# A change to a kernel

A Trainium2 kernel in Tile for eight cores. Each change is traced through the code before it is run; then its result is given, and at the end why.

## The inputs

From the reference program:

~~~python
kernel_name = 'mk_xattn_ffn_d2_seqx_r4_4a5bc8'
~~~

The reference program's inputs, by name, type and shape, before any split over the cores:

~~~text
x: bfloat16 [4, 512, 256]
ctx_1024: bfloat16 [4, 64, 256]
L0_xattn_tab_g: bfloat16 [256]
L0_xattn_tab_b: bfloat16 [256]
L0_xattn_vid_g: bfloat16 [256]
L0_xattn_vid_b: bfloat16 [256]
L0_xattn_Wq: bfloat16 [256, 768]
L0_xattn_Wk: bfloat16 [256, 768]
L0_xattn_Wv: bfloat16 [256, 768]
L0_xattn_q_g: bfloat16 [768]
L0_xattn_q_b: bfloat16 [768]
L0_xattn_k_g: bfloat16 [768]
L0_xattn_k_b: bfloat16 [768]
L0_xattn_Wo: bfloat16 [768, 256]
L0_xattn_bo: bfloat16 [256]
L0_ffn_w_gate: bfloat16 [1024, 256]
L0_ffn_w_up: bfloat16 [1024, 256]
L0_ffn_w_down: bfloat16 [256, 1024]
L1_xattn_W: bfloat16 [256, 512]
L1_xattn_b: bfloat16 [256]
L1_ffn_Wr: bfloat16 [256, 8]
L1_ffn_Wg: bfloat16 [8, 256, 512]
L1_ffn_Wu: bfloat16 [8, 256, 512]
L1_ffn_Wd: bfloat16 [8, 512, 256]
L1_ffn_Sg: bfloat16 [256, 512]
L1_ffn_Su: bfloat16 [256, 512]
L1_ffn_Sd: bfloat16 [512, 256]
~~~

## The kernel

This version passes the check below.

~~~python
from concourse import mybir
from concourse.masks import make_identity
F32 = mybir.dt.float32
BF = mybir.dt.bfloat16
FH = mybir.dt.float16
ALU = mybir.AluOpType
AF = mybir.ActivationFunctionType
AX = mybir.AxisListType
ET = mybir.EngineType
EPS = 1e-5
MAGIC = 12582912.0
P = 128
def input_shard_spec():
    return {
        "x": (("core_a", "core_b"), "hbm", None),
        "ctx_1024": (("core_a", "core_b"), None, None),
    }
def kernel(tc, ins, outs):
    nc = tc.nc
    out = outs[0]
    with (
        tc.sbuf_pool(name="cst", bufs=1) as cp,
        tc.sbuf_pool(name="at", bufs=1) as ap,
        tc.sbuf_pool(name="wk", bufs=2) as wp,
        tc.sbuf_pool(name="st", bufs=4) as sp,
        tc.psum_pool(name="ps", bufs=8) as pp,
    ):
        mine = cp.tile([P, 2, 256], BF, name="mine")
        with tc.manual_schedule(engines={ET.PE, ET.Activation, ET.DVE, ET.Pool, ET.SP}):
            body(tc, ins, cp, ap, wp, sp, pp, mine)
        every = cp.tile([P, 8, 2, 256], BF, name="every", tag="big")
        with tc.collective(replica_groups=[list(range(8))], shared_outs=[every[:]], sems=1) as cc:
            (recv,) = cc.sems
            cc.remote_dma_broadcast_einops(every[:], mine[:], remote_sem=recv, repeat="R p t f -> S p R t f")
            cc.wait_inc(recv, 16, acquire=[every[:]])
        nc.sync.dma_start(out=out[:, :, :].rearrange("b s d -> (b s) d").rearrange("(r t p) f -> p r t f", t=2, p=P), in_=every[:])
def body(tc, ins, cp, ap, wp, sp, pp, mine):
    nc = tc.nc
    V, S, G, PE, sy = nc.vector, nc.scalar, nc.gpsimd, nc.tensor, nc.sync
    x, ctxd = ins["x"], ins["ctx_1024"]
    def psf():
        return pp.tile([P, 512], F32, name="b", tag="b")
    def psb():
        return pp.tile([P, 1024], BF, name="bb", tag="b")
    def psh():
        return pp.tile([P, 1024], FH, name="bh", tag="b")
    def load(name, shape, ap_, eng, dt=BF):
        t = cp.tile(shape, dt, name=name)
        eng.dma_start(out=t[:], in_=ap_)
        return t
    def s1(name, w=1, bufs=None):
        return sp.tile([P, w], F32, name=name, bufs=bufs)
    xa = load("xa", [P, 2, 256], x[0, :, :].rearrange("(t p) f -> p t f", p=P), sy)
    xt_ = [xa[:, 0, :], xa[:, 1, :]]
    ctx = load("ctx", [64, 256], ctxd[0, :, :], S)
    vecs = cp.tile([32, 128], BF, name="vecs")
    idf = cp.tile([P, P], F32, name="idf")
    make_identity(nc, idf[:])
    vrow = {}
    r0 = 0
    for nm, n, eng in (("vid_g", 2, sy), ("vid_b", 2, sy), ("tab_g", 2, S), ("tab_b", 2, S), ("k_g", 6, G), ("k_b", 6, G), ("q_g", 6, G), ("q_b", 6, G)):
        eng.dma_start(out=vecs[r0:r0 + n, :], in_=ins["L0_xattn_" + nm][:].rearrange("(c p) -> c p", p=P))
        vrow[nm] = r0
        r0 += n
    S.preload_act_table_set("natural_log_exp_and_others")
    Wk = load("Wk", [P, 2, 768], ins["L0_xattn_Wk"][:, :].rearrange("(k p) n -> p k n", p=P), sy)
    Wq = load("Wq", [P, 2, 768], ins["L0_xattn_Wq"][:, :].rearrange("(k p) n -> p k n", p=P), sy)
    wgu = cp.tile([P, 16, 256], BF, name="wgu", tag="big")
    wraw = {"g": wgu[:, 0:8, :], "u": wgu[:, 8:16, :]}
    sy.dma_start(out=wraw["g"], in_=ins["L0_ffn_w_gate"][:, :].rearrange("(c p) n -> p c n", p=P))
    sy.dma_start(out=wraw["u"], in_=ins["L0_ffn_w_up"][:, :].rearrange("(c p) n -> p c n", p=P))
    Wv = load("Wv", [P, 2, 768], ins["L0_xattn_Wv"][:, :].rearrange("(k p) n -> p k n", p=P), sy)
    wraw["d"] = load("wd", [P, 2, 1024], ins["L0_ffn_w_down"][:, :].rearrange("(c p) n -> p c n", p=P), sy)[:]
    wflat = {n: w.rearrange("p a b -> p (a b)") for n, w in wraw.items()}
    Wo = load("Wo", [P, 6, 256], ins["L0_xattn_Wo"][:, :].rearrange("(c p) n -> p c n", p=P), sy)
    bo = load("bo", [1, 256], ins["L0_xattn_bo"][:].rearrange("(o n) -> o n", o=1), G)
    b1 = load("b1", [1, 256], ins["L1_xattn_b"][:].rearrange("(o n) -> o n", o=1), G)
    Wrb = load("Wrb", [P, 2, 8], ins["L1_ffn_Wr"][:, :].rearrange("(k p) n -> p k n", p=P), G)
    W1 = load("W1", [P, 2, 512], ins["L1_xattn_W"][:, :].rearrange("(c p) n -> p c n", p=P), sy)
    Eg, Eu, Ed = [], [], []
    srcs = [(ins["L1_ffn_Sg"][:, :], ins["L1_ffn_Su"][:, :], ins["L1_ffn_Sd"][:, :])]
    srcs += [(ins["L1_ffn_Wg"][e, :, :], ins["L1_ffn_Wu"][e, :, :], ins["L1_ffn_Wd"][e, :, :]) for e in range(8)]
    for i, (va, vb, vd_) in enumerate(srcs):
        Eg.append(load(f"Eg{i}", [P, 2, 512], va.rearrange("(k p) n -> p k n", p=P), sy))
        Eu.append(load(f"Eu{i}", [P, 2, 512], vb.rearrange("(k p) n -> p k n", p=P), sy))
        Ed.append(load(f"Ed{i}", [P, 4, 256], vd_.rearrange("(k p) n -> p k n", p=P), sy))
    def const_col(name, val):
        c = cp.tile([P, 1], F32, name=name)
        V.memset(c[:], val)
        return c
    c_eps2 = const_col("c_eps2", EPS * EPS)
    c_eps = const_col("c_eps", EPS)
    c_nmag = const_col("c_nmag", -MAGIC)
    mhalf = const_col("mhalf", -0.5)
    ones = cp.tile([P, P], BF, name="ones")
    V.memset(ones[:], 1.0)
    onesf = cp.tile([P, P], F32, name="onesf")
    V.memset(onesf[:], 1.0)
    inv64 = cp.tile([64, P], BF, name="inv64")
    V.memset(inv64[:], 1.0 / 64)
    kd = ap.tile([P, 6, 2, 64], F32, name="kd")
    V.memset(kd[:], 0.0)
    vdh = ap.tile([P, 6, 2, 64], FH, name="vdh")
    V.memset(vdh[:], 0.0)
    vdl = ap.tile([P, 6, 2, 64], FH, name="vdl")
    V.memset(vdl[:], 0.0)
    ident = cp.tile([P, P], BF, name="ident")
    V.tensor_copy(out=ident[:], in_=idf[:])
    identh = cp.tile([P, P], FH, name="identh")
    V.tensor_copy(out=identh[:], in_=idf[:])
    def stats(src, n):
        st = s1("bs", 6)
        V.bn_stats(out=st[:n, :], in_=src)
        mv = s1("mv", 2)
        V.bn_aggr(out=mv[:n, :], in_=st[:n, :])
        return mv
    def rstd_act(var, n, scale, biasc):
        l = s1("lnv")
        S.activation(l[:n, :], var, AF.Ln, bias=biasc[:n, :], scale=scale)
        r = s1("rst")
        S.activation(r[:n, :], l[:n, :], AF.Exp, scale=-0.5)
        return r
    def rstd_pow(var):
        v = s1("vpe")
        V.tensor_scalar(v[:], var, EPS, None, ALU.add)
        r = s1("rsp")
        G.tensor_tensor(out=r[:], in0=v[:], in1=mhalf[:], op=ALU.pow)
        return r
    mvx = [stats(xt_[0], P)]
    rx = [rstd_act(mvx[0][:, 1:2], P, 1.0 + EPS, c_eps2)]
    mvx.append(stats(xt_[1], P))
    rx.append(rstd_act(mvx[1][:, 1:2], P, 1.0 + EPS, c_eps2))
    mvc = stats(ctx[:, :], 64)
    rc = rstd_act(mvc[:64, 1:2], 64, 1.0, c_eps)
    pv = psb()
    PE.transpose(pv[:, 0:32], vecs[:, :], ident[:32, :32])
    xp = [psf(), psf()]
    for t in range(2):
        xn = wp.tile([P, 256], F32, name="xn", tag="xc")
        V.tensor_scalar(xn[:], xt_[t], mvx[t][:, 0:1], rx[t][:], ALU.subtract, ALU.mult)
        for k in range(2):
            PE.transpose(xp[k][:, t * P:(t + 1) * P], xn[:, k * P:(k + 1) * P], idf[:])
    cn = wp.tile([64, 256], F32, name="cn", tag="q1")
    V.tensor_scalar(cn[:], ctx[:], mvc[:64, 0:1], rc[:64, :], ALU.subtract, ALU.mult)
    pc = psf()
    for k in range(2):
        PE.transpose(pc[:, k * 64:(k + 1) * 64], cn[:, k * P:(k + 1) * P], idf[:64, :64])
    vc = cp.tile([P, 32], F32, name="vc")
    V.tensor_copy(out=vc[:], in_=pv[:, 0:32])
    kgs = cp.tile([P, 12], F32, name="kgs")
    V.tensor_scalar(kgs[:], vc[:, vrow["k_g"]:vrow["k_g"] + 12], 0.125, None, ALU.mult)
    qg0, qb0 = vrow["q_g"], vrow["q_b"]
    def col(nm, k):
        return vc[:, vrow[nm] + k:vrow[nm] + k + 1]
    c32 = ap.tile([P, 2, 64], F32, name="c32")
    ch = ap.tile([P, 2, 64], FH, name="ch")
    cl = ap.tile([P, 2, 64], FH, name="cl")
    for k in range(2):
        V.tensor_scalar(c32[:, k, :], pc[:, k * 64:(k + 1) * 64], col("tab_g", k), col("tab_b", k), ALU.mult, ALU.add)
    V.tensor_copy(out=ch[:], in_=c32[:])
    V.tensor_tensor(out=cl[:], in0=c32[:], in1=ch[:], op=ALU.subtract)
    y32 = ap.tile([P, 2, 256], F32, name="y32")
    yh = ap.tile([P, 2, 256], FH, name="yh")
    yl = ap.tile([P, 2, 256], FH, name="yl")
    for k in range(2):
        V.tensor_scalar(y32[:, k, :], xp[k][:, 0:256], col("vid_g", k), col("vid_b", k), ALU.mult, ALU.add)
        S.copy(yh[:, k, :], y32[:, k, :])
    kst = sp.tile([64, 2, 6], F32, name="kst")
    kps = []
    for h in range(2):
        p = psf()
        n = 0
        for k in range(2):
            for c_ in (ch, cl):
                PE.matmul(p[:64, 0:384], lhsT=c_[:, k, :], rhs=Wk[:, k, h * 384:(h + 1) * 384], start=(n == 0), stop=(n == 3))
                n += 1
        kps.append(p)
    V.tensor_tensor(out=yl[:], in0=y32[:], in1=yh[:], op=ALU.subtract)
    wqm = s1("wqm", 2, 1)
    Wqh = ap.tile([P, 2, 768], FH, name="Wqh")
    Wql = ap.tile([P, 2, 768], FH, name="Wql")
    junk = wp.tile([P, 1024], BF, name="junk", tag="hq")
    for k in range(2):
        S.activation(junk[:, 0:768], Wq[:, k, :], AF.Copy, scale=1.0 / 768, accum_out=wqm[:, k:k + 1])
    def wq_split(k):
        V.tensor_scalar(Wqh[:, k, :], Wq[:, k, :], wqm[:, k:k + 1], None, ALU.subtract)
        V.scalar_tensor_tensor(out=Wql[:, k, :], in0=Wq[:, k, :], scalar=wqm[:, k:k + 1], in1=Wqh[:, k, :], op0=ALU.subtract, op1=ALU.subtract)
    wq_split(0)
    qps = [psf() for _ in range(3)]
    def q_mm(k):
        for c in range(6):
            for n, (w_, y_) in enumerate(((Wqh, yh), (Wqh, yl), (Wql, yh))):
                PE.matmul(qps[c // 2][:, (c % 2) * 256:(c % 2) * 256 + 256], lhsT=w_[:, k, c * P:(c + 1) * P], rhs=y_[:, k, :], start=(k == 0 and n == 0 and c % 2 == 0), stop=(k == 1 and n == 2 and c % 2 == 1))
    for h in range(2):
        V.bn_stats(out=kst[:, h, :], in_=kps[h][:64, 0:384])
    kmv = sp.tile([64, 2], F32, name="kmv")
    V.bn_aggr(out=kmv[:], in_=kst[:].rearrange("p a b -> p (a b)"))
    rk = rstd_act(kmv[:, 1:2], 64, 1.0, c_eps)
    wq_split(1)
    asum = [s1(f"asum{i}", bufs=1) for i in range(3)]
    jw = wp.tile([P, 2048], BF, name="jw", tag="tb")
    S.activation(jw[:], wflat["g"], AF.Abs, accum_out=asum[0][:])
    kn = wp.tile([64, 768], F32, name="kn", tag="w4")
    for h in range(2):
        V.tensor_scalar(kn[:, h * 384:(h + 1) * 384], kps[h][:64, 0:384], kmv[:, 0:1], rk[:64, :], ALU.subtract, ALU.mult)
    q_mm(0)
    pk = psf()
    for c in range(6):
        PE.transpose(pk[:, c * 64:(c + 1) * 64], kn[:, c * P:(c + 1) * P], idf[:64, :64])
    q_mm(1)
    kT = wp.tile([P, 6, 64], F32, name="kT", tag="kT", bufs=1)
    V.tensor_tensor(out=kT[:], in0=pk[:, 0:384].rearrange("p (c j) -> p c j", c=6), in1=kgs[:, 0:6].unsqueeze(2).broadcast_to([P, 6, 64]), op=ALU.mult)
    V.tensor_tensor(out=kT[:], in0=kT[:], in1=kgs[:, 6:12].unsqueeze(2).broadcast_to([P, 6, 64]), op=ALU.add)
    for h in range(2):
        ps_ = slice(h * 64, (h + 1) * 64)
        V.tensor_tensor(out=kd[ps_, :, h, :], in0=kT[ps_, :, :], in1=vc[ps_, qg0:qg0 + 6].unsqueeze(2).broadcast_to([64, 6, 64]), op=ALU.mult)
    pvv = psf()
    for c in range(6):
        n = 0
        for k in range(2):
            for c_ in (ch, cl):
                PE.matmul(pvv[:, c * 64:(c + 1) * 64], lhsT=Wv[:, k, c * P:(c + 1) * P], rhs=c_[:, k, :], start=(n == 0), stop=(n == 3))
                n += 1
    qT = ap.tile([P, 6, 256], F32, name="qTa")
    qs = ap.tile([P, 6, 256], F32, name="qs")
    for i in range(3):
        sl = slice(i * 2, i * 2 + 2)
        S.copy(qT[:, sl, :], qps[i][:].rearrange("p (a b) -> p a b", a=2))
        S.activation(qs[:, sl, :], qps[i][:].rearrange("p (a b) -> p a b", a=2), AF.Square)
    v32 = ap.tile([P, 6, 64], F32, name="v32")
    S.copy(v32[:].rearrange("p c j -> p (c j)"), pvv[:, 0:384])
    for h in range(2):
        ps_ = slice(h * 64, (h + 1) * 64)
        G.tensor_copy(out=vdh[ps_, :, h, :], in_=v32[ps_, :, :])
        G.tensor_tensor(out=vdl[ps_, :, h, :], in0=v32[ps_, :, :], in1=vdh[ps_, :, h, :], op=ALU.subtract)
    Cb = ap.tile([P, 768], F32, name="Cb")
    pcb = [psf(), psf()]
    for c in range(6):
        for g_ in range(2):
            ps_ = slice(g_ * 64, (g_ + 1) * 64)
            PE.matmul(pcb[g_][:, c * 64:(c + 1) * 64], lhsT=vc[ps_, qb0 + c:qb0 + c + 1].broadcast_to([64, P]), rhs=kT[ps_, c, :], start=True, stop=True)
    for g_ in range(2):
        S.copy(Cb[:].rearrange("p (c g j) -> p c g j", c=6, g=2)[:, :, g_, :], pcb[g_][:, 0:384].rearrange("p (c j) -> p c j", c=6))
    rq = []
    for t in range(2):
        pq = psf()
        for c in range(6):
            PE.matmul(pq[:, 0:1], lhsT=qs[:, c, t * P:(t + 1) * P], rhs=onesf[:, 0:1], start=(c == 0), stop=(c == 5))
        rq.append(rstd_act(pq[:, 0:1], P, 1.0 / 768, c_eps))
    mw = [s1(f"mw{i}", bufs=1) for i in range(3)]
    rw = [s1(f"rw{i}", bufs=1) for i in range(3)]
    mw127 = s1("mw127", 3, 1)
    def wmean(i):
        pm = psf()
        PE.matmul(pm[:, 0:1], lhsT=onesf[:], rhs=asum[i][:], start=True, stop=True)
        V.tensor_scalar(mw[i][:], pm[:, 0:1], 1.0 / 262144, 1e-5, ALU.mult, ALU.max)
        V.reciprocal(out=rw[i][:], in_=mw[i][:])
        V.tensor_scalar(mw127[:, i:i + 1], mw[i][:], 1.0 / 127, None, ALU.mult)
    tbs = {}
    def tern(i, n):
        tb = wp.tile([P, 2048], BF, name="tb")
        for q in range(2):
            ta = wp.tile([P, 1024], F32, name="ta", bufs=1)
            G.tensor_scalar(ta[:], wflat[n][:, q * 1024:(q + 1) * 1024], rw[i][:], MAGIC, ALU.mult, ALU.add)
            S.activation(tb[:, q * 1024:(q + 1) * 1024], ta[:], AF.Sign, bias=c_nmag[:])
        tbs[n] = tb
    WT = {"d": cp.tile([P, 8, 256], BF, name="wTd"), "g": cp.tile([P, 2, 1024], BF, name="wTg"), "u": cp.tile([P, 2, 1024], BF, name="wTu")}
    def tern_T(n, q, eng):
        tb = tbs[n]
        p = psb()
        if n == "d":
            for i in range(4):
                for k in range(2):
                    c = q * 4 + i
                    PE.transpose(p[:, i * 256 + k * P:i * 256 + (k + 1) * P], tb[:, k * 1024 + c * P:k * 1024 + (c + 1) * P], ident[:])
            o = WT[n][:, q * 4:(q + 1) * 4, :].rearrange("p a b -> p (a b)")
        else:
            for c in range(8):
                PE.transpose(p[:, c * P:(c + 1) * P], tb[:, c * 256 + q * P:c * 256 + (q + 1) * P], ident[:])
            o = WT[n][:, q, :]
        if eng is V:
            V.tensor_copy(out=o, in_=p[:])
        else:
            S.copy(o, p[:])
    sims, mxs = [None, None], [None, None]
    def sim_mm(t):
        sim = wp.tile([P, 768], F32, name="sim", tag="w4")
        sims[t] = sim
        for h in range(2):
            p = psf()
            for i in range(3):
                c = h * 3 + i
                PE.matmul(p[:, i * P:(i + 1) * P], lhsT=qT[:, c, t * P:(t + 1) * P], rhs=kd[:, c, :, :].rearrange("p a b -> p (a b)"), start=True, stop=True)
            V.scalar_tensor_tensor(out=sim[:, h * 384:(h + 1) * 384], in0=p[:, 0:384], scalar=rq[t][:], in1=Cb[:, h * 384:(h + 1) * 384], op0=ALU.mult, op1=ALU.add)
    def h12(t):
        return sims[t][:].rearrange("p (h j) -> p h j", h=12)
    def sm_max(t):
        mx = s1("mx", 12)
        V.tensor_reduce(out=mx[:], in_=h12(t), axis=AX.X, op=ALU.max)
        V.tensor_tensor(out=h12(t), in0=h12(t), in1=mx[:].unsqueeze(2).broadcast_to([P, 12, 64]), op=ALU.subtract)
        S.activation(sims[t][:], sims[t][:], AF.Exp)
    def sm_norm(t):
        sm = s1("sm", 12)
        V.tensor_reduce(out=sm[:], in_=h12(t), axis=AX.X, op=ALU.add)
        rs = s1("rs", 12)
        V.reciprocal(out=rs[:], in_=sm[:])
        V.tensor_tensor(out=h12(t), in0=h12(t), in1=rs[:].unsqueeze(2).broadcast_to([P, 12, 64]), op=ALU.mult)
    VW = ap.tile([P, 6, 256], F32, name="VW")
    def vw():
        for cc in range(3):
            p = psf()
            for i in range(2):
                c = cc * 2 + i
                for n, v_ in enumerate((vdh, vdl)):
                    PE.matmul(p[:, i * 256:(i + 1) * 256], lhsT=v_[:, c, :, :].rearrange("p a b -> p (a b)"), rhs=Wo[:, c, :], start=(n == 0), stop=(n == 1))
            S.copy(VW[:, cc * 2:cc * 2 + 2, :], p[:].rearrange("p (a b) -> p a b", a=2))
    x1p = [None, None]
    def attn_out(t):
        AT = wp.tile([P, 768], F32, name="AT")
        for h in range(2):
            p = psf()
            for i in range(3):
                c = h * 3 + i
                PE.transpose(p[:, i * P:(i + 1) * P], sims[t][:, c * P:(c + 1) * P], idf[:])
            S.copy(AT[:, h * 384:(h + 1) * 384], p[:, 0:384])
        po = psf()
        PE.matmul(po[:, 0:256], lhsT=ident[:], rhs=xt_[t], start=True, stop=False)
        PE.matmul(po[:, 0:256], lhsT=ones[0:1, :], rhs=bo[:, :], start=False, stop=False)
        for c in range(6):
            PE.matmul(po[:, 0:256], lhsT=AT[:, c * P:(c + 1) * P], rhs=VW[:, c, :], start=False, stop=(c == 5))
        x1 = wp.tile([P, 256], F32, name="x1")
        S.copy(x1[:], po[:, 0:256])
        x1p[t] = x1
    F = [dict(), dict()]
    def f1(t):
        d, x1 = F[t], x1p[t]
        mv = stats(x1[:], P)
        r = rstd_pow(mv[:, 1:2])
        xc = wp.tile([P, 256], F32, name="xc")
        V.tensor_scalar(xc[:], x1[:], mv[:, 0:1], None, ALU.subtract)
        am = s1("am")
        V.tensor_reduce(out=am[:], in_=xc[:], axis=AX.X, op=ALU.max, apply_absolute_value=True)
        a = s1("a_")
        V.tensor_scalar(a[:], am[:], r[:], 1e-5, ALU.mult, ALU.max)
        ra = s1("ra")
        V.reciprocal(out=ra[:], in_=a[:])
        f = s1("f_")
        V.tensor_scalar(f[:], ra[:], r[:], 127.0, ALU.mult, ALU.mult)
        q1 = wp.tile([P, 256], F32, name="q1")
        V.tensor_scalar(q1[:], xc[:], f[:], MAGIC, ALU.mult, ALU.add)
        qq = wp.tile([P, 256], BF, name="qq")
        V.tensor_scalar(qq[:], q1[:], MAGIC, 127.0, ALU.subtract, ALU.min)
        sg = s1("sg", 2)
        V.tensor_scalar(sg[:], mw127[:, 0:2], a[:], None, ALU.mult)
        d["sg"] = sg
        p = psb()
        for k in range(2):
            PE.transpose(p[:, k * P:(k + 1) * P], qq[:, k * P:(k + 1) * P], ident[:])
        qTt = wp.tile([P, 256], BF, name="qT")
        S.copy(qTt[:], p[:, 0:256])
        d["qT"] = qTt
    def f2(t):
        d = F[t]
        hh = wp.tile([P, 1024], F32, name="hh", tag="w4")
        ah2 = s1("ah2", 2)
        d["hh"], d["ah2"] = hh, ah2
        sg = d["sg"]
        for h in range(2):
            pg, pu = psf(), psf()
            hs = slice(h * 512, (h + 1) * 512)
            for k in range(2):
                PE.matmul(pg[:], lhsT=d["qT"][:, k * P:(k + 1) * P], rhs=WT["g"][:, k, hs], start=(k == 0), stop=(k == 1))
            for k in range(2):
                PE.matmul(pu[:], lhsT=d["qT"][:, k * P:(k + 1) * P], rhs=WT["u"][:, k, hs], start=(k == 0), stop=(k == 1))
            gs = wp.tile([P, 512], F32, name="gs", tag="AT")
            S.activation(gs[:], pg[:], AF.Silu, scale=sg[:, 0:1])
            V.tensor_tensor(out=hh[:, hs], in0=gs[:], in1=pu[:], op=ALU.mult)
            V.tensor_reduce(out=ah2[:, h:h + 1], in_=hh[:, hs], axis=AX.X, op=ALU.max, apply_absolute_value=True)
    def f3(t):
        d = F[t]
        hh, ah2, sg = d["hh"], d["ah2"], d["sg"]
        ah = s1("ah")
        V.tensor_tensor(out=ah[:], in0=ah2[:, 0:1], in1=ah2[:, 1:2], op=ALU.max)
        V.tensor_scalar(ah[:], ah[:], sg[:, 1:2], 1e-5, ALU.mult, ALU.max)
        rh = s1("rh")
        V.reciprocal(out=rh[:], in_=ah[:])
        f2_ = s1("f2")
        V.tensor_scalar(f2_[:], rh[:], sg[:, 1:2], 127.0, ALU.mult, ALU.mult)
        sd = s1("sd")
        hq = wp.tile([P, 1024], BF, name="hq")
        hT = wp.tile([P, 1024], BF, name="hT")
        p = psb()
        for h in range(2):
            hs = slice(h * 512, (h + 1) * 512)
            V.tensor_scalar(hh[:, hs], hh[:, hs], f2_[:], MAGIC, ALU.mult, ALU.add)
            V.tensor_scalar(hq[:, hs], hh[:, hs], MAGIC, 127.0, ALU.subtract, ALU.min)
            for c in range(h * 4, h * 4 + 4):
                PE.transpose(p[:, c * P:(c + 1) * P], hq[:, c * P:(c + 1) * P], ident[:])
            S.copy(hT[:, hs], p[:, hs])
        V.tensor_scalar(sd[:], ah[:], mw127[:, 2:3], None, ALU.mult)
        d["hT"], d["sd"] = hT, sd
    def f4(t):
        d = F[t]
        pd = psf()
        for c in range(8):
            PE.matmul(pd[:, 0:256], lhsT=d["hT"][:, c * P:(c + 1) * P], rhs=WT["d"][:, c, :], start=(c == 0), stop=(c == 7))
        x2 = wp.tile([P, 256], F32, name="x2")
        V.scalar_tensor_tensor(out=x2[:], in0=pd[:, 0:256], scalar=d["sd"][:], in1=x1p[t][:], op0=ALU.mult, op1=ALU.add)
        d["x2"] = x2
    W1T = cp.tile([P, 2, 256], FH, name="W1T")
    W2T = cp.tile([P, 2, 256], BF, name="W2T")
    cst1 = cp.tile([P, 256], F32, name="cst1")
    Wr = cp.tile([P, 2, 8], F32, name="Wr")
    def w1_prep():
        w1m = s1("w1m", 2, 1)
        V.tensor_reduce(out=w1m[:], in_=W1[:, :, 0:256], axis=AX.X, op=ALU.add)
        V.tensor_scalar(w1m[:], w1m[:], 1.0 / 256, None, ALU.mult)
        W1c = cp.tile([P, 2, 256], FH, name="W1c")
        for e in range(2):
            V.tensor_scalar(W1c[:, e, :], W1[:, e, 0:256], w1m[:, e:e + 1], None, ALU.subtract)
        p1, p2 = psh(), psb()
        for k in range(2):
            for e in range(2):
                PE.transpose(p1[:, k * 256 + e * P:k * 256 + (e + 1) * P], W1c[:, e, k * P:(k + 1) * P], identh[:])
                PE.transpose(p2[:, k * 256 + e * P:k * 256 + (e + 1) * P], W1[:, e, 256 + k * P:256 + (k + 1) * P], ident[:])
        S.copy(W1T[:].rearrange("p a b -> p (a b)"), p1[:, 0:512])
        S.copy(W2T[:].rearrange("p a b -> p (a b)"), p2[:, 0:512])
        pcs = psf()
        for k in range(2):
            PE.matmul(pcs[:, k * P:(k + 1) * P], lhsT=ctx[:, k * P:(k + 1) * P], rhs=inv64[:, :], start=True, stop=True)
        cm = cp.tile([P, 2, P], FH, name="cm")
        S.copy(cm[:].rearrange("p a b -> p (a b)"), pcs[:, 0:256])
        pb = psf()
        PE.matmul(pb[:, 0:256], lhsT=ones[0:1, :], rhs=b1[:, :], start=True, stop=False)
        for k in range(2):
            PE.matmul(pb[:, 0:256], lhsT=cm[:, k, :], rhs=W2T[:, k, :], start=False, stop=(k == 1))
        S.copy(cst1[:], pb[:, 0:256])
        G.tensor_copy(out=Wr[:], in_=Wrb[:])
    def l1(t):
        d = F[t]
        x2 = d["x2"]
        x2b = wp.tile([P, 256], FH, name="x2b")
        S.copy(x2b[:], x2[:])
        mv = stats(x2[:], P)
        r = rstd_pow(mv[:, 1:2])
        x2c = wp.tile([P, 256], F32, name="x2c", tag="q1")
        G.tensor_tensor(out=x2c[:], in0=x2[:], in1=cst1[:], op=ALU.add)
        p = psh()
        for k in range(2):
            PE.transpose(p[:, k * P:(k + 1) * P], x2b[:, k * P:(k + 1) * P], identh[:])
        x2T = wp.tile([P, 256], FH, name="x2T")
        S.copy(x2T[:], p[:, 0:256])
        pl = psf()
        for k in range(2):
            PE.matmul(pl[:, 0:256], lhsT=x2T[:, k * P:(k + 1) * P], rhs=W1T[:, k, :], start=(k == 0), stop=(k == 1))
        x3 = wp.tile([P, 256], F32, name="x3")
        V.scalar_tensor_tensor(out=x3[:], in0=pl[:, 0:256], scalar=r[:], in1=x2c[:], op0=ALU.mult, op1=ALU.add)
        d["x3"] = x3
    def router_a(t):
        d = F[t]
        x3 = d["x3"]
        mv = stats(x3[:], P)
        r = rstd_pow(mv[:, 1:2])
        xm = wp.tile([P, 256], F32, name="xm", tag="xc")
        V.tensor_scalar(xm[:], x3[:], mv[:, 0:1], r[:], ALU.subtract, ALU.mult)
        p = psf()
        for k in range(2):
            PE.transpose(p[:, k * P:(k + 1) * P], xm[:, k * P:(k + 1) * P], idf[:])
        xT = wp.tile([P, 2, P], BF, name="xT")
        S.copy(xT[:].rearrange("p a b -> p (a b)"), p[:, 0:256])
        xTf = wp.tile([P, 2, P], F32, name="xTf")
        V.tensor_copy(out=xTf[:].rearrange("p a b -> p (a b)"), in_=p[:, 0:256])
        d["xT"], d["xTf"] = xT, xTf
    def router_b(t):
        d = F[t]
        pr = psf()
        for k in range(2):
            PE.matmul(pr[:, 0:8], lhsT=d["xTf"][:, k, :], rhs=Wr[:, k, :], start=(k == 0), stop=(k == 1))
        lg = s1("lg", 8)
        V.tensor_copy(out=lg[:], in_=pr[:, 0:8])
        m8 = s1("m8", 8)
        V.max(out=m8[:], in_=lg[:])
        nm = s1("nm")
        V.tensor_scalar(nm[:], m8[:, 0:1], m8[:, 1:2], -0.5, ALU.add, ALU.mult)
        th = s1("th", 8)
        S.activation(th[:], lg[:], AF.Tanh, bias=nm[:])
        mk = s1("mk", 8)
        V.tensor_scalar(mk[:], lg[:], m8[:, 1:2], 1.0 / (2.0 + 1e-20), ALU.is_ge, ALU.mult)
        w = s1("w_", 8)
        V.scalar_tensor_tensor(out=w[:], in0=th[:], scalar=1.0, in1=mk[:], op0=ALU.add, op1=ALU.mult)
        d["w"], d["acc"] = w, d["x3"]
    def gu(t, i):
        d = F[t]
        pg, pu = psf(), psf()
        for p, E in ((pg, Eg), (pu, Eu)):
            for m in range(4):
                for k in range(2):
                    PE.matmul(p[:, m * P:(m + 1) * P], lhsT=E[i][:, k, m * P:(m + 1) * P], rhs=d["xT"][:, k, :], start=(k == 0), stop=(k == 1))
        sg_ = wp.tile([P, 512], BF, name="sg_")
        S.activation(sg_[:], pg[:], AF.Silu)
        he = wp.tile([P, 512], BF, name="he")
        V.tensor_tensor(out=he[:], in0=sg_[:], in1=pu[:], op=ALU.mult)
        d["he"] = he
        return he
    def down(t, i, he):
        d = F[t]
        py = psf()
        for k in range(4):
            PE.matmul(py[:, 0:256], lhsT=he[:, k * P:(k + 1) * P], rhs=Ed[i][:, k, :], start=(k == 0), stop=(k == 3))
        if i == 8:
            V.scalar_tensor_tensor(out=mine[:, t, :], in0=py[:, 0:256], scalar=d["w"][:, 7:8], in1=d["acc"][:], op0=ALU.mult, op1=ALU.add)
            return
        na = wp.tile([P, 256], F32, name="acc", tag=f"acc{t}")
        if i == 0:
            V.tensor_tensor(out=na[:], in0=py[:, 0:256], in1=d["acc"][:], op=ALU.add)
        else:
            V.scalar_tensor_tensor(out=na[:], in0=py[:, 0:256], scalar=d["w"][:, i - 1:i], in1=d["acc"][:], op0=ALU.mult, op1=ALU.add)
        d["acc"] = na
    sim_mm(0)
    wmean(0)
    S.activation(jw[:], wflat["u"], AF.Abs, accum_out=asum[1][:])
    sm_max(0)
    sim_mm(1)
    wmean(1)
    tern(0, "g")
    vw()
    sm_norm(0)
    S.activation(jw[:], wflat["d"], AF.Abs, accum_out=asum[2][:])
    tern(1, "u")
    attn_out(0)
    sm_max(1)
    wmean(2)
    tern_T("g", 0, V)
    tern_T("g", 1, V)
    sm_norm(1)
    tern_T("u", 0, V)
    tern_T("u", 1, S)
    attn_out(1)
    tern(2, "d")
    f1(0)
    tern_T("d", 0, S)
    f2(0)
    tern_T("d", 1, V)
    f1(1)
    f3(0)
    f2(1)
    w1_prep()
    f4(0)
    l1(0)
    f3(1)
    router_a(0)
    f4(1)
    router_b(0)
    l1(1)
    hp = gu(0, 0)
    router_a(1)
    h2 = gu(0, 1)
    down(0, 0, hp)
    hp = h2
    router_b(1)
    for i in range(2, 9):
        h2 = gu(0, i)
        down(0, i - 1, hp)
        hp = h2
    h2 = gu(1, 0)
    down(0, 8, hp)
    hp = h2
    for i in range(1, 9):
        h2 = gu(1, i)
        down(1, i - 1, hp)
        hp = h2
    down(1, 8, hp)
~~~

## The check

Each version is built for the chip and then run in the instruction-level simulator with its race detector on. The run must end, and the outputs must be finite and agree with the reference within bounds. A version can fail by a data race, a semaphore race, a deadlock, NaN or inf, wrong values, a read of memory that it has not written, or a refusal by the build. The simulator fills memory that was never written with NaN and refuses most reads of bytes that still belong to an earlier tile. Tile gives a tile its slot at its first write; tiles of one tag take their slots in the order in which the code first writes them, while other ready work may be reordered; a deadlock over slots is found when the kernel is built.

## Change 1, to the kernel above

~~~diff
--- before.py
+++ after.py
@@ -53,26 +53,28 @@
     xa = load("xa", [P, 2, 256], x[0, :, :].rearrange("(t p) f -> p t f", p=P), sy)
     xt_ = [xa[:, 0, :], xa[:, 1, :]]
     ctx = load("ctx", [64, 256], ctxd[0, :, :], S)
-    vecs = cp.tile([32, 128], BF, name="vecs")
     idf = cp.tile([P, P], F32, name="idf")
     make_identity(nc, idf[:])
+    vecA = cp.tile([8, 128], BF, name="vecA")
+    vecB = cp.tile([24, 128], BF, name="vecB")
     vrow = {}
-    r0 = 0
-    for nm, n, eng in (("vid_g", 2, sy), ("vid_b", 2, sy), ("tab_g", 2, S), ("tab_b", 2, S), ("k_g", 6, G), ("k_b", 6, G), ("q_g", 6, G), ("q_b", 6, G)):
-        eng.dma_start(out=vecs[r0:r0 + n, :], in_=ins["L0_xattn_" + nm][:].rearrange("(c p) -> c p", p=P))
-        vrow[nm] = r0
-        r0 += n
+    for i, nm in enumerate(("vid_g", "vid_b", "tab_g", "tab_b")):
+        sy.dma_start(out=vecA[2 * i:2 * i + 2, :], in_=ins["L0_xattn_" + nm][:].rearrange("(c p) -> c p", p=P))
+        vrow[nm] = 2 * i
+    for i, nm in enumerate(("k_g", "k_b", "q_g", "q_b")):
+        G.dma_start(out=vecB[6 * i:6 * i + 6, :], in_=ins["L0_xattn_" + nm][:].rearrange("(c p) -> c p", p=P))
+        vrow[nm] = 8 + 6 * i
+    Wk = load("Wk", [P, 2, 768], ins["L0_xattn_Wk"][:, :].rearrange("(k p) n -> p k n", p=P), S)
+    Wq = load("Wq", [P, 2, 768], ins["L0_xattn_Wq"][:, :].rearrange("(k p) n -> p k n", p=P), S)
     S.preload_act_table_set("natural_log_exp_and_others")
-    Wk = load("Wk", [P, 2, 768], ins["L0_xattn_Wk"][:, :].rearrange("(k p) n -> p k n", p=P), sy)
-    Wq = load("Wq", [P, 2, 768], ins["L0_xattn_Wq"][:, :].rearrange("(k p) n -> p k n", p=P), sy)
+    Wv = load("Wv", [P, 2, 768], ins["L0_xattn_Wv"][:, :].rearrange("(k p) n -> p k n", p=P), sy)
     wgu = cp.tile([P, 16, 256], BF, name="wgu", tag="big")
     wraw = {"g": wgu[:, 0:8, :], "u": wgu[:, 8:16, :]}
     sy.dma_start(out=wraw["g"], in_=ins["L0_ffn_w_gate"][:, :].rearrange("(c p) n -> p c n", p=P))
     sy.dma_start(out=wraw["u"], in_=ins["L0_ffn_w_up"][:, :].rearrange("(c p) n -> p c n", p=P))
-    Wv = load("Wv", [P, 2, 768], ins["L0_xattn_Wv"][:, :].rearrange("(k p) n -> p k n", p=P), sy)
+    Wo = load("Wo", [P, 6, 256], ins["L0_xattn_Wo"][:, :].rearrange("(c p) n -> p c n", p=P), sy)
     wraw["d"] = load("wd", [P, 2, 1024], ins["L0_ffn_w_down"][:, :].rearrange("(c p) n -> p c n", p=P), sy)[:]
     wflat = {n: w.rearrange("p a b -> p (a b)") for n, w in wraw.items()}
-    Wo = load("Wo", [P, 6, 256], ins["L0_xattn_Wo"][:, :].rearrange("(c p) n -> p c n", p=P), sy)
     bo = load("bo", [1, 256], ins["L0_xattn_bo"][:].rearrange("(o n) -> o n", o=1), G)
     b1 = load("b1", [1, 256], ins["L1_xattn_b"][:].rearrange("(o n) -> o n", o=1), G)
     Wrb = load("Wrb", [P, 2, 8], ins["L1_ffn_Wr"][:, :].rearrange("(k p) n -> p k n", p=P), G)
@@ -88,12 +90,19 @@
         c = cp.tile([P, 1], F32, name=name)
         V.memset(c[:], val)
         return c
+    ones = cp.tile([P, P], BF, name="ones")
+    V.memset(ones[:], 1.0)
+    def warm(n):
+        p = psf()
+        for _ in range(n):
+            PE.matmul(p[:], lhsT=ones[:], rhs=ones[:, 0:1].broadcast_to([P, 512]), start=True, stop=True)
+    warm(10)
     c_eps2 = const_col("c_eps2", EPS * EPS)
     c_eps = const_col("c_eps", EPS)
     c_nmag = const_col("c_nmag", -MAGIC)
     mhalf = const_col("mhalf", -0.5)
-    ones = cp.tile([P, P], BF, name="ones")
-    V.memset(ones[:], 1.0)
+    onesh = cp.tile([P, 1], FH, name="onesh")
+    V.memset(onesh[:], 1.0)
     onesf = cp.tile([P, P], F32, name="onesf")
     V.memset(onesf[:], 1.0)
     inv64 = cp.tile([64, P], BF, name="inv64")
@@ -132,8 +141,6 @@
     rx.append(rstd_act(mvx[1][:, 1:2], P, 1.0 + EPS, c_eps2))
     mvc = stats(ctx[:, :], 64)
     rc = rstd_act(mvc[:64, 1:2], 64, 1.0, c_eps)
-    pv = psb()
-    PE.transpose(pv[:, 0:32], vecs[:, :], ident[:32, :32])
     xp = [psf(), psf()]
     for t in range(2):
         xn = wp.tile([P, 256], F32, name="xn", tag="xc")
@@ -146,12 +153,19 @@
     for k in range(2):
         PE.transpose(pc[:, k * 64:(k + 1) * 64], cn[:, k * P:(k + 1) * P], idf[:64, :64])
     vc = cp.tile([P, 32], F32, name="vc")
-    V.tensor_copy(out=vc[:], in_=pv[:, 0:32])
     kgs = cp.tile([P, 12], F32, name="kgs")
-    V.tensor_scalar(kgs[:], vc[:, vrow["k_g"]:vrow["k_g"] + 12], 0.125, None, ALU.mult)
+    pva = psb()
+    PE.transpose(pva[:, 0:8], vecA[:, :], ident[:8, :8])
+    V.tensor_copy(out=vc[:, 0:8], in_=pva[:, 0:8])
     qg0, qb0 = vrow["q_g"], vrow["q_b"]
     def col(nm, k):
         return vc[:, vrow[nm] + k:vrow[nm] + k + 1]
+    wqm = s1("wqm", 2, 1)
+    Wqh = ap.tile([P, 2, 768], FH, name="Wqh")
+    Wql = ap.tile([P, 2, 768], FH, name="Wql")
+    junk = wp.tile([P, 1024], BF, name="junk", tag="hq")
+    for k in range(2):
+        S.activation(junk[:, 0:768], Wq[:, k, :], AF.Copy, scale=1.0 / 768, accum_out=wqm[:, k:k + 1])
     c32 = ap.tile([P, 2, 64], F32, name="c32")
     ch = ap.tile([P, 2, 64], FH, name="ch")
     cl = ap.tile([P, 2, 64], FH, name="cl")
@@ -175,13 +189,14 @@
                 PE.matmul(p[:64, 0:384], lhsT=c_[:, k, :], rhs=Wk[:, k, h * 384:(h + 1) * 384], start=(n == 0), stop=(n == 3))
                 n += 1
         kps.append(p)
+    pvv = psf()
+    for c in range(6):
+        n = 0
+        for k in range(2):
+            for c_ in (ch, cl):
+                PE.matmul(pvv[:, c * 64:(c + 1) * 64], lhsT=Wv[:, k, c * P:(c + 1) * P], rhs=c_[:, k, :], start=(n == 0), stop=(n == 3))
+                n += 1
     V.tensor_tensor(out=yl[:], in0=y32[:], in1=yh[:], op=ALU.subtract)
-    wqm = s1("wqm", 2, 1)
-    Wqh = ap.tile([P, 2, 768], FH, name="Wqh")
-    Wql = ap.tile([P, 2, 768], FH, name="Wql")
-    junk = wp.tile([P, 1024], BF, name="junk", tag="hq")
-    for k in range(2):
-        S.activation(junk[:, 0:768], Wq[:, k, :], AF.Copy, scale=1.0 / 768, accum_out=wqm[:, k:k + 1])
     def wq_split(k):
         V.tensor_scalar(Wqh[:, k, :], Wq[:, k, :], wqm[:, k:k + 1], None, ALU.subtract)
         V.scalar_tensor_tensor(out=Wql[:, k, :], in0=Wq[:, k, :], scalar=wqm[:, k:k + 1], in1=Wqh[:, k, :], op0=ALU.subtract, op1=ALU.subtract)
@@ -191,15 +206,28 @@
         for c in range(6):
             for n, (w_, y_) in enumerate(((Wqh, yh), (Wqh, yl), (Wql, yh))):
                 PE.matmul(qps[c // 2][:, (c % 2) * 256:(c % 2) * 256 + 256], lhsT=w_[:, k, c * P:(c + 1) * P], rhs=y_[:, k, :], start=(k == 0 and n == 0 and c % 2 == 0), stop=(k == 1 and n == 2 and c % 2 == 1))
+    pvb = psb()
+    PE.transpose(pvb[:, 0:24], vecB[:, :], ident[:24, :24])
+    V.tensor_copy(out=vc[:, 8:32], in_=pvb[:, 0:24])
+    V.tensor_scalar(kgs[:], vc[:, 8:20], 0.125, None, ALU.mult)
     for h in range(2):
         V.bn_stats(out=kst[:, h, :], in_=kps[h][:64, 0:384])
     kmv = sp.tile([64, 2], F32, name="kmv")
     V.bn_aggr(out=kmv[:], in_=kst[:].rearrange("p a b -> p (a b)"))
     rk = rstd_act(kmv[:, 1:2], 64, 1.0, c_eps)
     wq_split(1)
-    asum = [s1(f"asum{i}", bufs=1) for i in range(3)]
-    jw = wp.tile([P, 2048], BF, name="jw", tag="tb")
-    S.activation(jw[:], wflat["g"], AF.Abs, accum_out=asum[0][:])
+    v32 = ap.tile([P, 6, 64], F32, name="v32")
+    S.copy(v32[:].rearrange("p c j -> p (c j)"), pvv[:, 0:384])
+    for h in range(2):
+        ps_ = slice(h * 64, (h + 1) * 64)
+        G.tensor_copy(out=vdh[ps_, :, h, :], in_=v32[ps_, :, :])
+        G.tensor_tensor(out=vdl[ps_, :, h, :], in0=v32[ps_, :, :], in1=vdh[ps_, :, h, :], op=ALU.subtract)
+    asum = [s1(f"asum{i}", 2, 1) for i in range(3)]
+    def abs_sum(i, n):
+        for q in range(2):
+            jw = wp.tile([P, 1024], BF, name="jw", tag="hq")
+            S.activation(jw[:], wflat[n][:, q * 1024:(q + 1) * 1024], AF.Abs, accum_out=asum[i][:, q:q + 1])
+    abs_sum(0, "g")
     kn = wp.tile([64, 768], F32, name="kn", tag="w4")
     for h in range(2):
         V.tensor_scalar(kn[:, h * 384:(h + 1) * 384], kps[h][:64, 0:384], kmv[:, 0:1], rk[:64, :], ALU.subtract, ALU.mult)
@@ -214,25 +242,18 @@
     for h in range(2):
         ps_ = slice(h * 64, (h + 1) * 64)
         V.tensor_tensor(out=kd[ps_, :, h, :], in0=kT[ps_, :, :], in1=vc[ps_, qg0:qg0 + 6].unsqueeze(2).broadcast_to([64, 6, 64]), op=ALU.mult)
-    pvv = psf()
-    for c in range(6):
-        n = 0
-        for k in range(2):
-            for c_ in (ch, cl):
-                PE.matmul(pvv[:, c * 64:(c + 1) * 64], lhsT=Wv[:, k, c * P:(c + 1) * P], rhs=c_[:, k, :], start=(n == 0), stop=(n == 3))
-                n += 1
     qT = ap.tile([P, 6, 256], F32, name="qTa")
-    qs = ap.tile([P, 6, 256], F32, name="qs")
+    qs = ap.tile([P, 6, 256], FH, name="qs")
     for i in range(3):
         sl = slice(i * 2, i * 2 + 2)
         S.copy(qT[:, sl, :], qps[i][:].rearrange("p (a b) -> p a b", a=2))
-        S.activation(qs[:, sl, :], qps[i][:].rearrange("p (a b) -> p a b", a=2), AF.Square)
-    v32 = ap.tile([P, 6, 64], F32, name="v32")
-    S.copy(v32[:].rearrange("p c j -> p (c j)"), pvv[:, 0:384])
-    for h in range(2):
-        ps_ = slice(h * 64, (h + 1) * 64)
-        G.tensor_copy(out=vdh[ps_, :, h, :], in_=v32[ps_, :, :])
-        G.tensor_tensor(out=vdl[ps_, :, h, :], in0=v32[ps_, :, :], in1=vdh[ps_, :, h, :], op=ALU.subtract)
+        S.activation(qs[:, sl, :], qps[i][:].rearrange("p (a b) -> p a b", a=2), AF.Square, scale=0.0625)
+    rq = []
+    def row_stat(t):
+        pq = psf()
+        for c in range(6):
+            PE.matmul(pq[:, 0:1], lhsT=qs[:, c, t * P:(t + 1) * P], rhs=onesh[:], start=(c == 0), stop=(c == 5))
+        rq.append(rstd_act(pq[:, 0:1], P, 256.0 / 768, c_eps))
     Cb = ap.tile([P, 768], F32, name="Cb")
     pcb = [psf(), psf()]
     for c in range(6):
@@ -241,21 +262,15 @@
             PE.matmul(pcb[g_][:, c * 64:(c + 1) * 64], lhsT=vc[ps_, qb0 + c:qb0 + c + 1].broadcast_to([64, P]), rhs=kT[ps_, c, :], start=True, stop=True)
     for g_ in range(2):
         S.copy(Cb[:].rearrange("p (c g j) -> p c g j", c=6, g=2)[:, :, g_, :], pcb[g_][:, 0:384].rearrange("p (c j) -> p c j", c=6))
-    rq = []
-    for t in range(2):
-        pq = psf()
-        for c in range(6):
-            PE.matmul(pq[:, 0:1], lhsT=qs[:, c, t * P:(t + 1) * P], rhs=onesf[:, 0:1], start=(c == 0), stop=(c == 5))
-        rq.append(rstd_act(pq[:, 0:1], P, 1.0 / 768, c_eps))
-    mw = [s1(f"mw{i}", bufs=1) for i in range(3)]
+    row_stat(0)
+    mwc = s1("mwc", 3, 1)
     rw = [s1(f"rw{i}", bufs=1) for i in range(3)]
-    mw127 = s1("mw127", 3, 1)
     def wmean(i):
         pm = psf()
-        PE.matmul(pm[:, 0:1], lhsT=onesf[:], rhs=asum[i][:], start=True, stop=True)
-        V.tensor_scalar(mw[i][:], pm[:, 0:1], 1.0 / 262144, 1e-5, ALU.mult, ALU.max)
-        V.reciprocal(out=rw[i][:], in_=mw[i][:])
-        V.tensor_scalar(mw127[:, i:i + 1], mw[i][:], 1.0 / 127, None, ALU.mult)
+        for q in range(2):
+            PE.matmul(pm[:, 0:1], lhsT=onesf[:], rhs=asum[i][:, q:q + 1], start=(q == 0), stop=(q == 1))
+        V.tensor_scalar(mwc[:, i:i + 1], pm[:, 0:1], 1.0 / 262144, 1e-5, ALU.mult, ALU.max)
+        V.reciprocal(out=rw[i][:], in_=mwc[:, i:i + 1])
     tbs = {}
     def tern(i, n):
         tb = wp.tile([P, 2048], BF, name="tb")
@@ -335,23 +350,25 @@
     def f1(t):
         d, x1 = F[t], x1p[t]
         mv = stats(x1[:], P)
-        r = rstd_pow(mv[:, 1:2])
         xc = wp.tile([P, 256], F32, name="xc")
         V.tensor_scalar(xc[:], x1[:], mv[:, 0:1], None, ALU.subtract)
+        r = rstd_pow(mv[:, 1:2])
         am = s1("am")
         V.tensor_reduce(out=am[:], in_=xc[:], axis=AX.X, op=ALU.max, apply_absolute_value=True)
         a = s1("a_")
-        V.tensor_scalar(a[:], am[:], r[:], 1e-5, ALU.mult, ALU.max)
-        ra = s1("ra")
-        V.reciprocal(out=ra[:], in_=a[:])
+        V.tensor_scalar(a[:], am[:], 1.0 / 127, 1e-5 * EPS ** 0.5 / 127, ALU.mult, ALU.max)
         f = s1("f_")
-        V.tensor_scalar(f[:], ra[:], r[:], 127.0, ALU.mult, ALU.mult)
+        V.reciprocal(out=f[:], in_=a[:])
         q1 = wp.tile([P, 256], F32, name="q1")
         V.tensor_scalar(q1[:], xc[:], f[:], MAGIC, ALU.mult, ALU.add)
         qq = wp.tile([P, 256], BF, name="qq")
         V.tensor_scalar(qq[:], q1[:], MAGIC, 127.0, ALU.subtract, ALU.min)
         sg = s1("sg", 2)
-        V.tensor_scalar(sg[:], mw127[:, 0:2], a[:], None, ALU.mult)
+        V.tensor_scalar(sg[:], mwc[:, 0:2], a[:], r[:], ALU.mult, ALU.mult)
+        fl = s1("fl")
+        V.reciprocal(out=fl[:], in_=sg[:, 1:2])
+        V.tensor_scalar(fl[:], fl[:], 1e-5 / 127, None, ALU.mult)
+        d["fl"] = fl
         d["sg"] = sg
         p = psb()
         for k in range(2):
@@ -380,12 +397,10 @@
         d = F[t]
         hh, ah2, sg = d["hh"], d["ah2"], d["sg"]
         ah = s1("ah")
-        V.tensor_tensor(out=ah[:], in0=ah2[:, 0:1], in1=ah2[:, 1:2], op=ALU.max)
-        V.tensor_scalar(ah[:], ah[:], sg[:, 1:2], 1e-5, ALU.mult, ALU.max)
-        rh = s1("rh")
-        V.reciprocal(out=rh[:], in_=ah[:])
+        V.tensor_scalar(ah[:], ah2[:, 0:1], ah2[:, 1:2], 1.0 / 127, ALU.max, ALU.mult)
+        V.tensor_tensor(out=ah[:], in0=ah[:], in1=d["fl"][:], op=ALU.max)
         f2_ = s1("f2")
-        V.tensor_scalar(f2_[:], rh[:], sg[:, 1:2], 127.0, ALU.mult, ALU.mult)
+        V.reciprocal(out=f2_[:], in_=ah[:])
         sd = s1("sd")
         hq = wp.tile([P, 1024], BF, name="hq")
         hT = wp.tile([P, 1024], BF, name="hT")
@@ -397,7 +412,7 @@
             for c in range(h * 4, h * 4 + 4):
                 PE.transpose(p[:, c * P:(c + 1) * P], hq[:, c * P:(c + 1) * P], ident[:])
             S.copy(hT[:, hs], p[:, hs])
-        V.tensor_scalar(sd[:], ah[:], mw127[:, 2:3], None, ALU.mult)
+        V.tensor_scalar(sd[:], ah[:], sg[:, 1:2], mwc[:, 2:3], ALU.mult, ALU.mult)
         d["hT"], d["sd"] = hT, sd
     def f4(t):
         d = F[t]
@@ -441,10 +456,10 @@
         x2 = d["x2"]
         x2b = wp.tile([P, 256], FH, name="x2b")
         S.copy(x2b[:], x2[:])
+        x2c = wp.tile([P, 256], F32, name="x2c", tag="q1")
+        G.tensor_tensor(out=x2c[:], in0=x2[:], in1=cst1[:], op=ALU.add)
         mv = stats(x2[:], P)
         r = rstd_pow(mv[:, 1:2])
-        x2c = wp.tile([P, 256], F32, name="x2c", tag="q1")
-        G.tensor_tensor(out=x2c[:], in0=x2[:], in1=cst1[:], op=ALU.add)
         p = psh()
         for k in range(2):
             PE.transpose(p[:, k * P:(k + 1) * P], x2b[:, k * P:(k + 1) * P], identh[:])
@@ -517,34 +532,36 @@
             V.scalar_tensor_tensor(out=na[:], in0=py[:, 0:256], scalar=d["w"][:, i - 1:i], in1=d["acc"][:], op0=ALU.mult, op1=ALU.add)
         d["acc"] = na
     sim_mm(0)
+    row_stat(1)
+    sim_mm(1)
+    abs_sum(1, "u")
+    sm_max(0)
     wmean(0)
-    S.activation(jw[:], wflat["u"], AF.Abs, accum_out=asum[1][:])
-    sm_max(0)
-    sim_mm(1)
+    vw()
+    tern(0, "g")
+    sm_norm(0)
     wmean(1)
-    tern(0, "g")
-    vw()
-    sm_norm(0)
-    S.activation(jw[:], wflat["d"], AF.Abs, accum_out=asum[2][:])
+    sm_max(1)
     tern(1, "u")
     attn_out(0)
-    sm_max(1)
-    wmean(2)
+    w1_prep()
+    sm_norm(1)
+    abs_sum(2, "d")
     tern_T("g", 0, V)
     tern_T("g", 1, V)
-    sm_norm(1)
+    wmean(2)
+    f1(0)
+    tern(2, "d")
+    attn_out(1)
     tern_T("u", 0, V)
     tern_T("u", 1, S)
-    attn_out(1)
-    tern(2, "d")
-    f1(0)
+    S.preload_act_table_set("silu_and_others")
+    f2(0)
+    f1(1)
     tern_T("d", 0, S)
-    f2(0)
     tern_T("d", 1, V)
-    f1(1)
     f3(0)
     f2(1)
-    w1_prep()
     f4(0)
     l1(0)
     f3(1)
~~~

### Trace

1. The hunks, in order.
 - `vecs` becomes `vecA` [8,128] and `vecB` [24,128]. `Wk` and `Wq` move to S, and `Wv` and `Wo` move earlier on sy.
 - `ones` is set earlier. `warm(10)` writes one tile of PSUM tag "b", and `onesh` FH is new.
 - `pv` splits into `pva` and `pvb`. The `wqm` block and `pvv` move up.
 - `abs_sum` uses tag "hq" in halves and `asum` becomes [P,2]. The `v32`/`vdh`/`vdl` block moves up.
 - `qs` becomes FH with scale 0.0625, and `row_stat` replaces the `rq` loop.
 - `mw` and `mw127` become `mwc`. The algebra of f1 and f3 changes, and `fl` is new.
 - In l1 the `x2c` add moves before `stats`.
 - The tail is reordered, with a new `preload_act_table_set("silu_and_others")`.

2. Vector rows. `vecA[2*i:2*i+2]` gives rows 0, 2, 4, 6 and ends at 8. `vecB[6*i:6*i+6]` gives 0, 6, 12, 18 and ends at 24. The `vrow` values are 0, 2, 4, 6, 8, 14, 20, 26, the same columns as before. The transposes use `ident[:8, :8]` and `ident[:24, :24]`, which match 8 and 24 partitions. The outputs are bf16 with even counts starting at column 0, so the Trainium skill's rule that a 2-byte PE transpose writes pairs of slots leaves every element at its own address.

3. Is a column of `vc` read before it is written? `c32` and `y32` read only columns 0 to 7, after `V.tensor_copy(out=vc[:, 0:8], ...)`. Columns 8 to 31 are written before `V.tensor_scalar(kgs[:], vc[:, 8:20], ...)`, and `kT`, `kd` and `pcb` come after that. `ident` is copied before both transposes.

4. `warm`: `ones` is memset just above it. The operands are bf16 and the output is 512 fp32, exactly one bank, with `start=True, stop=True` each time. Nothing reads the tile; its last access is a PE matmul, after which its slot can be released.

5. PSUM slots, by first write: warm 1, xp 2-3, pc 4, pva 5, kps 6-7, pvv 8. The next is `pvb`, since `qps` is first written later in `q_mm(0)`; it can take the slot of warm. `qps` needs three and `pk` one: xp0, xp1, pc and pva are free, their readers being `y32`, `c32` and the first `vc` copy. Then `pcb` takes two and `pq` one: `kn` has read kps, `v32` has read pvv, and both lines precede. At `pvb`, kps0, kps1, pvv and pvb are live; `qps` adds three, giving at most 7 of 8. No line needs a slot whose last reader comes later in the text.

6. The later tail. `w1_prep` now follows `attn_out(0)`. It takes p1, p2, pcs and pb, each drained by an S copy in the same function. Everything from `attn_out(0)` before it is drained by its own S copies. `cst1`, `W1T` and `Wr` are written well before `l1(0)`.

7. Tag "hq" has two slots: junk, six jw tiles, then hq(0) and hq(1). jw is written by S only, with no reader, so each slot frees on the S instruction. Tag "tb" now holds only g, u and d. The d tile reuses the slot of g, and `tern(2, "d")` follows both `tern_T("g", ...)` calls, whose PE transposes are its last readers. Could S wait at Sign on a transpose that needs S? The g transposes come from g's own tile, written earlier on S, and both drain on V. There is no cycle.

8. Tag "w4": kn, sim0, sim1, hh(0), hh(1). sim1 needs kn, last read by the `pk` transposes. hh(0) needs sim0, read in `attn_out(0)`. hh(1) needs sim1, read in `attn_out(1)`, which precedes `f2(0)`. Tag "rst" with 4: rx0, rx1, rc, rk, then rq0 on rx0 and rq1 on rx1, both consumed by `xn`. `row_stat(1)` precedes `sim_mm(1)`, so `rq[1]` exists.

9. `row_stat`: the square of 0.0625·q is q²/256, and `256.0 / 768` restores q²/768, with eps unchanged. FH against FH suits the matmul, with the sum in fp32 PSUM. Could fp16 harm it? Overflow would need |q| near 4096. Each term has relative rounding near 2^-11, which averages over 768 terms to about 1e-5 in the statistic. The kernel already passes `x2b` through FH, a coarser step. q of order 1 gives 0.004, above the subnormal range.

10. f1 algebra. Before: f = 127·r/a with a = am·r, so 127/am; sg = mw·am·r/127. Now: a = am/127, f = 1/a = 127/am, sg = mwc·a·r. They are equal. The floors differ only for degenerate rows, and the new one is positive. All scalars are fp32 [P,1] columns or immediates.

11. f3 algebra. Before: f2 = 127/max|hh| and sd = max|hh|·sg1·mw2/127. Now: ah = max|hh|/127, floored by fl = 1e-5/(127·sg1), f2 = 1/ah, sd = ah·sg1·mwc2. They are equal, floor included. `fl` is written in f1 and held in `d["fl"]`. Could sg1 be 0? Both mwc (at least 1e-5) and a are floored above 0, and r is positive.

12. `wmean`: two fp32 matmuls accumulate the two `asum` columns with start at q=0 and stop at q=1. The three calls follow their `abs_sum`. `mwc[:, 0:2]` is read in `f1(0)`, after wmean(0) and wmean(1); `mwc[:, 2:3]` in f3, after wmean(2).

13. Moved `pvv`: it needs `Wv`, `ch` and `cl`, all earlier. Each c runs its four matmuls before the next start clears the bank's bits, so finished sums keep their data. `vdh`/`vdl` need the memsets, issued far above. Each GpSimd pair works on the same partitions, so the Trainium skill's warning about a read of another core's partitions does not apply. `kn` still follows `rk`. `sm_norm(1)` precedes `attn_out(1)`, and `vw()` precedes `attn_out(0)`.

14. The table preload. Ln and Exp uses (rstd_act, sm_max) and the last Sign come before it; afterwards come Silu, copies and Tanh. The Trainium skill says the compiler back end puts a load before every activation that needs one. Whether the builder knows the name "silu_and_others" is not printed; the listed sets are examples, so nothing here shows a refusal.

15. Space: `qs` falls by 3072 bytes per partition; `vecA`/`vecB` add 256, and `fl`, `onesh` and `asum` add little. The total shrinks.

16. Weighing: no step leaves a fault. The riskiest new access is the reuse of the "tb" slot by `tern(2, "d")`, closed by both `tern_T("g", ...)` calls standing before it. What remains is the unseen table name and the fp16 statistic. The forecast is that the version should pass.

Verdict before the run: it passes the check (chance of passing: 84 in 100).

### Result

The version passed the check.

## Why change 1 passed

A near version deadlocked:

~~~text
concourse.bass_interp.DeadlockException: Deadlock detected!
Tile every_1515 (needed by I-1517, InstRemoteDMABroadcastHostgenTriggerAnt from kernel.py::32) is waiting for a slot of tag 'big' of pool 'cst' (bufs=1); all of that tag's slots are held by wgu_138.
Tile ta_558 (needed by I-559, InstTensorScalarPtr from kernel.py::275) is waiting for a slot of tag 'ta' (without tag= or offset=, a tile's tag is its name) of pool 'wk' (bufs=1); all of that tag's slots are held by ta_555.
[cut]
~~~

From that version to this one:

~~~diff
--- before.py
+++ after.py
@@ -223,7 +223,10 @@
         G.tensor_copy(out=vdh[ps_, :, h, :], in_=v32[ps_, :, :])
         G.tensor_tensor(out=vdl[ps_, :, h, :], in0=v32[ps_, :, :], in1=vdh[ps_, :, h, :], op=ALU.subtract)
-    asum = [s1(f"asum{i}", bufs=1) for i in range(3)]
-    jw = wp.tile([P, 2048], BF, name="jw", tag="tb")
-    S.activation(jw[:], wflat["g"], AF.Abs, accum_out=asum[0][:])
+    asum = [s1(f"asum{i}", 2, 1) for i in range(3)]
+    def abs_sum(i, n):
+        for q in range(2):
+            jw = wp.tile([P, 1024], BF, name="jw", tag="hq")
+            S.activation(jw[:], wflat[n][:, q * 1024:(q + 1) * 1024], AF.Abs, accum_out=asum[i][:, q:q + 1])
+    abs_sum(0, "g")
     kn = wp.tile([64, 768], F32, name="kn", tag="w4")
     for h in range(2):
@@ -265,5 +268,6 @@
     def wmean(i):
         pm = psf()
-        PE.matmul(pm[:, 0:1], lhsT=onesf[:], rhs=asum[i][:], start=True, stop=True)
+        for q in range(2):
+            PE.matmul(pm[:, 0:1], lhsT=onesf[:], rhs=asum[i][:, q:q + 1], start=(q == 0), stop=(q == 1))
         V.tensor_scalar(mwc[:, i:i + 1], pm[:, 0:1], 1.0 / 262144, 1e-5, ALU.mult, ALU.max)
         V.reciprocal(out=rw[i][:], in_=mwc[:, i:i + 1])
@@ -531,5 +535,5 @@
     row_stat(1)
     sim_mm(1)
-    S.activation(jw[:], wflat["u"], AF.Abs, accum_out=asum[1][:])
+    abs_sum(1, "u")
     sm_max(0)
     wmean(0)
@@ -543,5 +547,5 @@
     w1_prep()
     sm_norm(1)
-    S.activation(jw[:], wflat["d"], AF.Abs, accum_out=asum[2][:])
+    abs_sum(2, "d")
     tern_T("g", 0, V)
     tern_T("g", 1, V)
~~~

The weak place is tag `tb` of pool `wk`, with two slots (`bufs=2`). Change 1 moves the `d` abs pass behind `tern(1, "u")`. In the near version a single `jw` on tag `tb` was written three times, for `g`, `u` and `d`, so it kept its slot until the `d` pass. `tern(0, "g")` held the other slot until its transposes, which stand on PE behind `attn_out(0)`, whose matmuls wait for `S.copy` lines that follow the `Sign` of `tern(1, "u")` on S. The first `Sign` of `tern(1, "u")` therefore had no slot, and the `d` pass that would free `jw` stands later on the same engine, S.

The message fits: `ta_558` waits for `ta_555`, likely the second and first `ta` of `tern(1, "u")`, because the `Sign` that reads the first is stuck. `every_1515` waiting on `wgu_138` is the consequence. The printed part does not name `tb`; that link comes from the code.

`jw = wp.tile([P, 1024], BF, name="jw", tag="hq")` inside `abs_sum` prevents it: each half is its own tile, written once and never read, on another tag. `tb` then holds only g, u and d, and d takes g's slot after both `tern_T("g", ...)`. In the original kernel the `d` pass stood before `tern(1, "u")`, so `jw` was free in time. The deciding rule, that a tile keeps its slot through its last access, comes from the message and the code together.

On a chip. No chip run of this version is shown, and a pass in the simulator leaves that open.

The trace in hindsight. The forecast was right. Step 7 decided it: "Tag "tb" now holds only g, u and d", with the six `jw` tiles on `hq`. It did not spell out that the old `jw`, combined with the moved `d` pass, would have closed a cycle.

One detail is false: step 16 calls the reuse of the `tb` slot by `tern(2, "d")` new, but in the original kernel the d tile also followed g, after u had taken the slot of `jw`. Recounted: six `jw` tiles are three calls of two; `qs` saves 3072 bytes; 4096 squared over 256 is 65536, the edge of fp16.

Step 14 left the table name "silu_and_others" open, and the build accepted it. Step 9 estimated the fp16 statistic without the input values, and the values check settles that for these inputs.

To carry over. When a scratch tile that is never read is rewritten across several phases under `manual_schedule` and one of its writes moves, check that its last write precedes, on the same engine, the first write that needs its slot; one tile per use on a separate tag removed that dependence here.
